# A change to a kernel

A Trainium2 kernel in raw Bass. Each change is traced through the code before it is run; then its result is given, and at the end why.

## The inputs

The reference program's inputs, by name, type and shape:

~~~text
L0_attn_hidden_states: float32 [4, 256, 512]
L0_attn_Wq: float32 [4096, 512]
L0_attn_Wk: float32 [1024, 512]
L0_attn_Wv: float32 [1024, 512]
L0_attn_Wo: float32 [512, 4096]
L0_attn_Wg: float32 [4096, 512]
L0_attn_Win: float32 [32, 512]
L0_attn_dt_bias: float32 [32]
L0_attn_A_log_bias: float32 [32]
L0_attn_gnorm_w: float32 [128]
L0_ffn_w_gate: float32 [1376, 512]
L0_ffn_w_up: float32 [1376, 512]
L0_ffn_w_down: float32 [512, 1376]
L0_c: float32 [4, 512]
L0_wmod: float32 [512, 3072]
~~~

## The kernel

This version passes the check below. Parts that the changes do not touch are left out, as marked.

~~~python
from contextlib import ExitStack
import concourse.bass as bass
from concourse import mybir
ALU = mybir.AluOpType
ACT = mybir.ActivationFunctionType
F32 = mybir.dt.float32
F32R = mybir.dt.float32r
P = 128
B, L, HID = 4, 256, 512
H, KVH, D = 32, 8, 128
CHUNK = 128
INTER = 1376
EPS = 1e-5
GRP = H // KVH
KT = HID // P
NT = B * L // P
CPB = L // CHUNK
IT = -(-INTER // P)
HALF = B * L // 2
assert CHUNK == P and D == P and CPB == 2 and HALF == 512 and GRP == 4 and NT == 8
# ... lines 21 to 33 stand in the diff
def split_lo(engine, lo, full, hi):
    return engine.tensor_tensor(lo, full, hi.bitcast(F32), ALU.subtract)
# ... lines 36 to 39 left out
def build(nc, x_in, cT_in, wmod_in, wq_in, wg_in, wkv_in, wo_in, win_in, rows_in, gnorm_in,
          wgu_in, wd_in, cst_in, out):
    modrow = nc.dram_tensor("modrow", (2, B * HID), F32, kind="Internal").ap()
    gT_dram = nc.dram_tensor("gT_dram", (H, B * L), F32, kind="Internal").ap()
    with ExitStack() as outer:
        def sb(name, shape, dt=F32):
            return outer.enter_context(nc.sbuf_tensor(name, shape, dt))
        cst = sb("cst", [P, C_TRI])
        x1 = sb("x1", [P, NT, HID])
        hT_hi = sb("hT_hi", [P, KT, B * L], F32R)
        hT_lo = sb("hT_lo", [P, KT, B * L], F32R)
# ... lines 51 to 74 stand in the diff
        self.ps = banks
        self.stats_done = sem("stats_done")
# ... lines 77 to 85 left out
    def vector_stats(self, dve, t):
        nc = self.nc
        nc.vector.bn_stats(self.stats[:, t], self.x1[:, t]).then_inc(self.stats_done, 1)
        dve.wait_ge(self.stats_done, t + 1)
        nc.vector.bn_aggr(self.mv[:, t], self.stats[:, t]).then_inc(self.mv_done, 1)
    def half(self, i):
        return slice(i * NT // 2, (i + 1) * NT // 2)
    def vector_var(self, dve, i):
        dve.wait_ge(self.mv_done, (i + 1) * NT // 2)
        self.nc.vector.tensor_scalar(self.var[:, self.half(i)], self.mv[:, self.half(i), 1], EPS, None,
                                     ALU.add).then_inc(self.var_done, 1)
    def scalar_rstd(self, act, i):
        nc, var = self.nc, self.var[:, self.half(i)]
        act.wait_ge(self.var_done, i + 1)
        nc.scalar.activation(var, var, ACT.Ln).then_inc(self.lnvar_done, 1)
        act.wait_ge(self.lnvar_done, i + 1)
        nc.scalar.activation(self.rstd[:, self.half(i)], var, ACT.Exp, scale=-0.5)\
            .then_inc(self.rstd_done, 1)
# ... lines 104 to 110 stand in the diff
        self.nc.vector.tensor_scalar(self.xn_of(t), self.x1[:, t], self.mv[:, t, 0:1],
                                     self.rstd[:, t:t + 1], ALU.subtract, ALU.mult)\
# ... lines 113 to 123 left out
    def scalar_modulate(self, act, t):
# ... lines 125 to 128 left out
        for k in range(KT):
            last = self.nc.scalar.activation(self.hf[:, t % 2, k], self.bank(t)[:, k], ACT.Identity,
                                             bias=self.shift[:, k, b:b + 1],
                                             scale=self.scale[:, k, b:b + 1])
        last.then_inc(self.hf_done, 1)
    def vector_split(self, dve, t, with_lo=True):
        hi, lo = self.hT_hi[:, :, t * P:(t + 1) * P], self.hT_lo[:, :, t * P:(t + 1) * P]
        dve.wait_ge(self.hf_done, t + 1)
        split_hi(self.nc.vector, hi, self.hf[:, t % 2]).then_inc(self.hi_done, 1)
        if with_lo:
            dve.wait_ge(self.hi_done, t + 1)
            split_lo(self.nc.vector, lo, self.hf[:, t % 2], hi).then_inc(self.lo_done, 1)
    def pool_split_lo(self, pool, t):
# ... lines 142 to 156 stand in the diff
        def ps(name):
            return ctx.enter_context(nc.psum_tensor(name, [P, HALF], F32))
        def sem(name):
            return ctx.enter_context(nc.semaphore(name))
        wq_hi, wq_lo = (sb(n, [P, GRP, KT, D], F32R) for n in ("wq_hi", "wq_lo"))
        wg_hi, wg_lo = (sb(n, [P, GRP, KT, D], F32R) for n in ("wg_hi", "wg_lo"))
# ... lines 163 to 165 left out
        raw_kv, raw_o = sb("raw_kv", [P, KT, 2 * D]), sb("raw_o", [P, GRP, HID])
        qT = sb("qT", [P, 2, GRP, HALF])
        sg = sb("sg", [P, 2, GRP, HALF])
        dec = sb("dec", [P, 2, GRP, CPB, CHUNK])
        kr = sb("kr", [P, 2, CPB, D])
# ... lines 171 to 174 left out
        vw = sb("vw", [P, GRP, D])
        state = sb("state", [P, GRP, D])
        prob = sb("prob", [P, GRP, CHUNK])
        sq, sq_hi, sq_lo = sb("sq", [P, HALF]), sb("sq_hi", [P, HALF], F32R), sb("sq_lo", [P, HALF], F32R)
        rms = sb("rms", [P, HALF])
        z = sb("z_att", [P, GRP, CHUNK])
        z_hi, z_lo = sb("z_hi", [P, GRP, CHUNK], F32R), sb("z_lo", [P, GRP, CHUNK], F32R)
        sig = sb("sig", [P, HALF])
# ... lines 183 to 187 left out
        ps_q, ps_g, ps_kv, ps_s, ps_y, ps_st, ps_ss, ps_o = (
            ps(n) for n in ("ps_q", "ps_gt", "ps_kv", "ps_s", "ps_y", "ps_st", "ps_ss", "ps_o"))
        silu_c = sb("silu_c", [P, KT * B])
        win, win_hi, win_lo = (w[:].rearrange("p (k h) -> p k h", k=KT) for w in (q_cos, sq_hi, sq_lo))
        rows = prob[:, 1, 0:2 * H].rearrange("p (r h) -> p r h", r=2)
# ... lines 193 to 199 left out
        hf = dec[:, 1].rearrange("p (s h) c i -> p s (h c) i", s=2)
        wmod = {SA: qT[:, 1], CA: sg[:, 1]}
        mod_rows = sg[0:B, 0, 0:2]
        ps_rows = {SA: ps_q[0:B], CA: ps_g[0:B]}
# ... lines 204 to 206 left out
        ps_zT = ps_gT = [ps_st, ps_ss]
        wmod[GA] = raw_o
        wmod[GB] = [raw_kv[:, 0:2].rearrange("p k d -> p (k d)"),
                    raw_kv[:, 2:4].rearrange("p k d -> p (k d)"),
                    raw_q[:].rearrange("p k d -> p (k d)"), raw_g[:].rearrange("p k d -> p (k d)")]
        wmod[SB], wmod[CB] = qT[:, 0], sg[:, 0]
# ... lines 213 to 222 stand in the diff
        sin_k = cst[:, C_SIN:C_SIN + L].rearrange("p (c d) -> p c d", c=CPB)
        wh_loaded = sem("wh_loaded")
# ... lines 225 to 239 left out
        st_ready = sem("st_ready")
        ss_ready = sem("ss_ready")
        o_ready = sem("o_ready")
# ... lines 243 to 249 left out
        sig_done = sem("sig_done")
        sg_done = sem("sg_done")
# ... lines 252 to 259 left out
        vw_done = sem("vw_done")
        qe_done = sem("qe_done")
        state_done = sem("state_done")
        prob_done = sem("prob_done")
        sq_done = sem("sq_done")
        sqhi_done = sem("sqhi_done")
        sqlo_done = sem("sqlo_done")
        zz_done = sem("zz_done")
        lnss_done = sem("lnss_done")
        rms_done = sem("rms_done")
        z_done = sem("z_done")
        zhi_done = sem("zhi_done")
        zlo_done = sem("zlo_done")
# ... lines 273 to 275 left out
        sums_done = sem("sums_done")
# ... lines 277 to 283 left out
        rows_ready = sem("rows_ready")
# ... lines 285 to 296 left out
        gT_copied = sem("gT_copied")
        gT_stored = sem("gT_stored")
# ... lines 299 to 316 stand in the diff
                if m == GB:
                    for k in range(KT):
                        sp.dma_start(wmod[m][k], wmod_in[m][:, k]).then_inc(mod_loaded[m], 16)
                else:
                    sp.dma_start(wmod[m][:], wmod_in[m]).then_inc(mod_loaded[m], 16)
            def load_head(g, j, first=False):
                if not first:
                    sp.wait_ge(wh_split, g * 4 + j)
# ... lines 325 to 356 left out
            def step(g, t, project, next_batch, next_group):
                if t % 2 == 0 and next_batch:
                    sp.wait_ge(prob_done, g * 8 + (t + 1))
# ... lines 360 to 362 left out
                if next_group and t == 1:
                    sp.wait_ge(wo_split, g + 2)
                    load_o(g + 1)
                if next_group and t == 2:
                    sp.wait_ge(kv_split, g + 1)
                    load_kv(g + 1)
                if not next_group and t == 1:
# ... lines 370 to 384 stand in the diff
            def q_block(g, t, first=False):
                half, j = (t // 4 + 1) % 2, t % 4
# ... lines 387 to 395 left out
            def g_block(g, t, k_from, k_to, first=False):
# ... lines 397 to 405 left out
            def kv_batch(g, b):
# ... lines 407 to 418 left out
            def k_turn(g, b):
                pe.wait_ge(kr_done, g * 4 + (b + 2))
                pe.wait_ge(v_done, g * 4 + (b + 2))
                for c in range(CPB):
                    last = nc.tensor.transpose(ps_kv[:, c * P:(c + 1) * P], kr[:, (b + 1) % 2, c], ident)
                last.then_inc(kt_ready, 1)
            def out_product(g, t):
# ... lines 426 to 435 left out
            def mod_row(m):
                pe.wait_ge(mod_loaded[m], 16 * KT if m == GB else 16)
                for k in range(KT):
                    last = nc.tensor.matmul(ps_rows[m], silu_c[:, k * B:(k + 1) * B], weights(m, k),
                                            start=k == 0, stop=k == KT - 1)
                last.then_inc(rows_ready, 1)
# ... lines 442 to 486 left out
            pe.wait_ge(norm.lo_done, NT // 2)
# ... lines 488 to 491 left out
            pe.wait_ge(norm.lo_done, NT)
            softplus_argument()
            q_block(0, -3)
            softplus_turn()
            g_block(0, -3, 0, KT)
            q_block(0, -2)
            g_block(0, -2, 0, KT)
            pe.wait_ge(ones_done, 1)
# ... lines 500 to 517 stand in the diff
                    for h in range(GRP):
                        nc.tensor.matmul(ps_y[:, h * P:(h + 1) * P], state[:, h], qe[:, b % 2, h],
                                         start=h == 0, stop=False)
# ... lines 521 to 552 stand in the diff
                act.wait_ge(q_ready, g * 8 + (t + 5))
                if not first:
                    act.wait_ge(rope_done, g * 8 + (t + 4))
                nc.scalar.activation(q_sin[0:64], ps_q[64:128, :], ACT.Copy)
                nc.scalar.activation(q_sin[64:128], ps_q[0:64, :], ACT.Copy).then_inc(swap_done, 1)
            def exp_gate(g, t):
                act.wait_ge(g_ready, g * 8 + (t + 5))
                nc.scalar.activation(sig[:], ps_g[:], ACT.Exp, scale=-1.0).then_inc(esig_done, 1)
            def sigmoid(g, t):
                act.wait_ge(cap_done, g * 8 + (t + 5))
                nc.scalar.activation(sig[:], sig[:], ACT.Ln, bias=1.0).then_inc(lsig_done, 1)
                act.wait_ge(lsig_done, g * 8 + (t + 5))
                nc.scalar.activation(sig[:], sig[:], ACT.Exp, scale=-1.0).then_inc(sig_done, 1)
            def exp_g(g, b):
                par = (b + 1) % 2
                act.wait_ge(dec_loaded, g * 64 + 16 * (b + 2))
                nc.scalar.activation(qe[:, par], dec[:, par, :, 1], ACT.Exp).then_inc(expg_done, 1)
            def decays(g, b):
# ... lines 571 to 579 left out
            def copy_v(g, b):
                act.wait_ge(kv_ready, g * 4 + (b + 2))
                nc.scalar.activation(v[:, (b + 1) % 2],
                                     ps_kv[:].rearrange("p (c d) -> p c d", c=CPB)[:, :, D:2 * D],
                                     ACT.Copy).then_inc(v_done, 1)
            def copy_kT(g, b):
                act.wait_ge(kt_ready, g * 4 + (b + 2))
                nc.scalar.activation(kT[:, (b + 1) % 2], ps_kv[:, 0:CPB * P], ACT.Copy)\
                    .then_inc(kT_done, 1)
# ... lines 589 to 606 left out
            for t in range(-4, 0):
# ... lines 608 to 611 left out
                if t == -2:
                    act.wait_ge(cum_ready, 1)
                    nc.scalar.activation(tok[:, :, 0], ps_z, ACT.Copy, scale=-1.0).then_inc(exp_done, 1)
                    for i in range(2):
                        act.wait_ge(gT_ready, i + 1)
                        nc.scalar.activation(gT[i], ps_gT[i][0:H], ACT.Copy).then_inc(gT_copied, 1)
                sigmoid(0, t)
                if t == -4:
                    copy_kT(0, -1)
                    for i in range(2):
                        act.wait_ge(zT_ready, i + 1)
                        nc.scalar.activation(zT[i], ps_zT[i][0:H], ACT.Copy).then_inc(zT_copied, 1)
                    act.wait_ge(chain, CHAIN_ABS)
                    nc.scalar.activation(za, za, ACT.Exp, scale=-1.0).then_inc(exp_done, 1)
                if t == -2:
                    act.wait_ge(chain, CHAIN_DIFF)
                    nc.scalar.activation(zs, zs, ACT.Exp).then_inc(exp_done, 1)
# ... lines 629 to 670 stand in the diff
                dve.wait_ge(wh_loaded, g * 128 + 32 * (j + 1))
                split_hi(nc.vector, wq_hi[:, j], raw_q[:])
                split_hi(nc.vector, wg_hi[:, j], raw_g[:]).then_inc(wh_hi_done, 1)
                dve.wait_ge(wh_hi_done, g * 4 + (j + 1))
                split_lo(nc.vector, wq_lo[:, j], raw_q[:], wq_hi[:, j])
                split_lo(nc.vector, wg_lo[:, j], raw_g[:], wg_hi[:, j]).then_inc(wh_split, 1)
            def split_kv(g):
                dve.wait_ge(kv_loaded, g * 16 + 16)
                split_hi(nc.vector, wkv_hi[:], raw_kv[:]).then_inc(kv_hi_done, 1)
                dve.wait_ge(kv_hi_done, g + 1)
                split_lo(nc.vector, wkv_lo[:], raw_kv[:], wkv_hi[:]).then_inc(kv_split, 1)
            def split_o_hi(g):
                dve.wait_ge(wo_loaded, g * 16 + 16)
                split_hi(nc.vector, wo_hi[:], raw_o[:]).then_inc(wo_hi_done, 1)
# ... lines 685 to 687 left out
            def copy_scalars(g, b, first=False):
# ... lines 689 to 694 left out
            def rotate_k(g, b):
# ... lines 696 to 705 left out
            def rotate_q_cos(g, t):
                dve.wait_ge(swap_done, g * 8 + (t + 5))
                nc.vector.tensor_tensor(q_cos[:].rearrange("p (b i) -> p b i", b=2),
                                        ps_q[:].rearrange("p (b i) -> p b i", b=2), cosT, ALU.mult)\
                    .then_inc(qcos_done, 1)
            def rotate_q_add(g, t):
                half, j = (t // 4 + 1) % 2, t % 4
                dve.wait_ge(qcos_done, g * 8 + (t + 5))
                dve.wait_ge(qsin_done, g * 8 + (t + 5))
                nc.vector.tensor_tensor(qT[:, half, j], q_cos[:], q_sin[:], ALU.add)\
                    .then_inc(rope_done, 1)
            def cap(g, t):
                dve.wait_ge(esig_done, g * 8 + (t + 5))
                nc.vector.tensor_scalar(sig[:], sig[:], EXP_CAP, None, ALU.min).then_inc(cap_done, 1)
            def gate(g, t):
                half, j = (t // 4 + 1) % 2, t % 4
                dve.wait_ge(sig_done, g * 8 + (t + 5))
                nc.vector.scalar_tensor_tensor(sg[:, half, j], ps_g[:], gnorm[:], sig[:],
                                               ALU.mult, ALU.mult).then_inc(sg_done, 1)
            def add_out(g, t):
                dve.wait_ge(o_ready, g * 8 + (t + 1))
                nc.vector.tensor_tensor(x1[:, (t - 1) % NT], x1[:, (t - 1) % NT], ps_o[:], ALU.add)\
                    .then_inc(sums_done, 1)
# ... lines 729 to 755 left out
            def decay_rates():
                nc.vector.scalar_tensor_tensor(zq, zq, 1.0, zs, ALU.add, ALU.mult).then_inc(chain, 1)
# ... lines 758 to 763 left out
                nc.vector.scalar_tensor_tensor(gdec, tok[:, :, 1], -1.0,
                                               rate.unsqueeze(1).broadcast_to([P, NT, H]),
                                               ALU.mult, ALU.mult).then_inc(chain, 1)
            def chunk_end():
                dve.wait_ge(cum_ready, 1)
                dve.wait_ge(exp_done, 2)
                nc.vector.tensor_tensor(zs, ps_glast, tok[:, :, 0], ALU.add).then_inc(chain, 1)
# ... lines 771 to 791 stand in the diff
            nc.vector.reciprocal(silu_c[:], sig_c).then_inc(siluc_done, 1)
            dve.wait_ge(siluc_done, 2)
            nc.vector.tensor_tensor(silu_c[:], silu_c[:], cT, ALU.mult).then_inc(siluc_done, 1)
            for half in range(2):
# ... lines 796 to 799 left out
                if half == 1:
                    dve.wait_ge(mod_turned, 1)
                    nc.vector.tensor_copy(modT[:, 0], ps_modT[:, 0]).then_inc(modT_done, 1)
# ... lines 803 to 818 left out
            for t in range(-4, 0):
# ... lines 820 to 835 left out
                if t == -3:
                    softplus_series(1)
                    decay_rates()
                    split_head(0, 3)
                if t == -2:
                    chunk_end()
# ... lines 842 to 849 stand in the diff
                    last = nc.vector.scalar_tensor_tensor(
# ... lines 851 to 892 stand in the diff
        @block.gpsimd
        def _(pool):
            def mask(g, b):
                cells = dec[:, (b + 1) % 2].rearrange("p h c i -> p (h c) i")
                pool.wait_ge(expg_done, g * 4 + (b + 2))
                nc.gpsimd.tensor_tensor(cells, cells,
                                        future[:].unsqueeze(1).broadcast_to([P, GRP * CPB, CHUNK]),
                                        ALU.add).then_inc(mask_done, 1)
            def rotate_q_sin(g, t):
                pool.wait_ge(swap_done, g * 8 + (t + 5))
                q2 = q_sin[:].rearrange("p (b i) -> p b i", b=2)
                nc.gpsimd.tensor_tensor(q2, q2, sinT, ALU.mult).then_inc(qsin_done, 1)
# ... lines 905 to 931 left out
            for t in range(-4, 0):
                rotate_q_sin(0, t)
                if t == -4:
                    pool.wait_ge(norm.turned, NT)
                    nc.gpsimd.memset(x1[:], 0.0).then_inc(zeros_done, 1)
# ... lines 937 to 940 left out
            def step(g, t, project, next_batch, next_group):
                b, c = t // 2, t % 2
                if project:
                    rotate_q_sin(g, t)
                if c == 1 and next_batch:
                    weigh_v(g, b)
# ... lines 947 to 954 stand in the diff
        a_hi, a_lo = sb2("a_hi", [P, IT, B * L], F32R), sb2("a_lo", [P, IT, B * L], F32R)
        EARLY = 6
        raw_d = sb2("raw_d", [P, EARLY, HID])
        grow = sb2("grow", [P, B, HID])
        d_loaded = both.enter_context(nc.semaphore("d_loaded"))
        gb_loaded = both.enter_context(nc.semaphore("gb_loaded"))
        with ExitStack() as ctx:
            def sb(name, shape, dt=F32):
# ... lines 963 to 982 stand in the diff
            up_ready = sem("up_ready")
# ... lines 984 to 987 left out
            block = ctx.enter_context(nc.Block())
            def inner_tiles(engine, step):
                step(0, 0, 0, True, True)
                with engine.Fori(0, (IT - 3) // 2) as i:
                    step(i, 2, 1, True, True)
# ... lines 993 to 1013 stand in the diff
                def step(i, per, k, prefetch, next_split):
                    if prefetch:
                        sp.wait_ge(w_split, i * per + (k + 1))
                        load_w(i, per, k + 2, k % 2)
                inner_tiles(sp, step)
            @block.tensor
            def _(pe):
# ... lines 1021 to 1030 left out
                def step(i, per, k, prefetch, next_split):
                    pe.wait_ge(w_split, i * per + (k + 1))
                    for half in range(2):
                        if k == 0:
                            pe.wait_ge(norm.lo_done, (half + 1) * NT // 2)
                        else:
                            pe.wait_ge(prod_done, i * (2 * per) + (2 * k - 1 + half))
                        product(ps_g[half], k % 2, half, 0, gate_ready)
                        product(ps_u[half], k % 2, half, 1, up_ready)
# ... lines 1040 to 1047 stand in the diff
                    for half in range(2):
                        at = i * (2 * per) + (2 * k + half + 1)
# ... lines 1050 to 1055 left out
                        nc.scalar.activation(
                            a_hi[:, bass.ds(i * per + k, 1), half * HALF:(half + 1) * HALF],
                            prod[:, half].unsqueeze(1), ACT.Copy).then_inc(ahi_done, 1)
                inner_tiles(act, step)
            @block.vector
            def _(dve):
                def split_w(i, per, k):
                    s = k % 2
                    count = 16 * (k // 2 + 1)
                    dve.wait_ge(w_loaded[s], i * (8 * per) + count)
# ... lines 1066 to 1086 stand in the diff
                    for half in range(2):
                        at = i * (2 * per) + (2 * k + half + 1)
                        dve.wait_ge(silu_done, at)
                        dve.wait_ge(up_ready, at)
                        nc.vector.tensor_tensor(prod[:, half], ps_u[half][:], prod[:, half], ALU.mult)\
# ... lines 1092 to 1098 left out
        with ExitStack() as ctx:
            def sb(name, shape, dt=F32):
                return ctx.enter_context(nc.sbuf_tensor(name, shape, dt))
            def sem(name):
                return ctx.enter_context(nc.semaphore(name))
# ... lines 1104 to 1116 left out
            block = ctx.enter_context(nc.Block())
# ... lines 1118 to 1124 left out
            def _(act):
                act.wait_ge(d_loaded, 16)
                for k in range(IT):
                    if k == EARLY:
                        act.wait_ge(d2_loaded, 16)
                    nc.scalar.activation(d_hi(k), raw_tile(k), ACT.Copy).then_inc(dhi_done, 1)
# ... lines 1131 to 1218 left out
~~~

## The check

Each version is built for the chip and then run in the instruction-level simulator with its race detector on. The run must end, and the outputs must be finite and agree with the reference within bounds. A version can fail by a data race, a semaphore race, a deadlock, NaN or inf, wrong values, a read of memory that it has not written, or a refusal by the build. The simulator fills memory that was never written with NaN and refuses most reads of bytes that still belong to an earlier tile. The race detector takes semaphore waits and drains, with what follows from them, as order. Queue order serves between TensorE's matmuls and transposes, except in the row-tile case below; on another engine it does not order a compute instruction's write after an earlier compute instruction's read, whatever the distance. It also counts as data races, when nothing orders them, two engines on one PSUM bank and 32-partition quadrant, reads included; two matmuls from different row tiles of one tiling mode into one bank and quadrant; and two Pool instructions in which different Q7 cores both read or both write the same 16 partitions, the cores being counted from each operand's start partition. A wait on an engine's compute instruction covers its earlier compute instructions. Most reads of SBUF or PSUM bytes last written under another tensor's name are refused, padding included.

## Change 1, to the kernel above

~~~diff
--- before.py
+++ after.py
@@ -21,13 +21,14 @@
 C_ID, C_COST, C_SINT, C_COS, C_SIN, C_TRI, C_END = 0, 128, 384, 640, 896, 1152, 1280
 EXP_CAP = 1e18
 MASKED = -1e30
+POOL_TILES = 6
 SERIES, INNER = (13, 11, 9, 7, 5, 3), 3
 CHAIN_ABS = 3
 CHAIN_SQUARE = CHAIN_ABS + 4
 CHAIN_G = CHAIN_SQUARE + 1 + len(SERIES) + 4
 CHAIN_DIFF = CHAIN_G + 1
 CHAIN_END = CHAIN_DIFF + 1
-GUARD_END = 8
+GUARD_END = 4
 SA, CA, GA, SB, CB, GB = range(6)
 def split_hi(engine, hi, full):
     return engine.tensor_copy(hi, full)
@@ -51,24 +52,24 @@
         tok = sb("tok", [P, NT, 3, H])
         modT = sb("modT", [P, 4, KT, B])
         gnorm = sb("gnorm", [P, 1])
+        norm_rows = [sb("stats", [P, NT, 6]), sb("mv", [P, NT, 2]), sb("var", [P, NT]),
+                     sb("rstd", [P, NT])]
         ident = cst[:, C_ID:C_ID + P]
         block_attention(nc, cst, x1, hT_hi, hT_lo, tok, modT, gnorm, ident, modrow, gT_dram,
                         x_in, cT_in, wmod_in, wq_in, wg_in, wkv_in, wo_in, win_in, rows_in,
-                        gnorm_in, cst_in)
-        block_ffn(nc, x1, hT_hi, hT_lo, modT, ident, modrow, x_in, wgu_in, wd_in, out)
+                        gnorm_in, cst_in, norm_rows)
+        block_ffn(nc, x1, hT_hi, hT_lo, modT, ident, modrow, wgu_in, wd_in, out, norm_rows)
 class Norm:
-    def __init__(self, ctx, nc, tag, x1, hT_hi, hT_lo, shift, scale, ident, banks,
-                 in_place, hf):
+    def __init__(self, ctx, nc, tag, rows, x1, hT_hi, hT_lo, shift, scale, ident, banks,
+                 in_place, hf, rows_given=False):
         def sb(name, shape, dt=F32):
             return ctx.enter_context(nc.sbuf_tensor(name + tag, shape, dt))
         def sem(name):
             return ctx.enter_context(nc.semaphore(name + tag))
         self.nc, self.x1, self.hT_hi, self.hT_lo = nc, x1, hT_hi, hT_lo
         self.shift, self.scale, self.ident = shift, scale, ident
-        self.stats = sb("stats", [P, NT, 6])
-        self.mv = sb("mv", [P, NT, 2])
-        self.var = sb("var", [P, NT])
-        self.rstd = sb("rstd", [P, NT])
+        self.stats, self.mv, self.var, self.rstd = rows
+        self.rows_given = rows_given
         self.in_place = in_place
         self.xn = x1 if in_place else sb("xn", [P, 2, HID])
         self.hf = hf
@@ -104,7 +105,7 @@
     def xn_of(self, t):
         return self.xn[:, t if self.in_place else t % 2]
     def vector_normalise(self, dve, t):
-        if t % (NT // 2) == 0:
+        if t % (NT // 2) == 0 and not self.rows_given:
             dve.wait_ge(self.rstd_done, t // (NT // 2) + 1)
         if t >= 2 and not self.in_place:
             dve.wait_ge(self.turned, t - 1)
@@ -142,15 +143,9 @@
         hi, lo = self.hT_hi[:, :, t * P:(t + 1) * P], self.hT_lo[:, :, t * P:(t + 1) * P]
         pool.wait_ge(self.hi_done, t + 1)
         split_lo(self.nc.gpsimd, lo, self.hf[:, t % 2], hi).then_inc(self.lo_done, 1)
-    def vector_all(self, dve):
-        for t in range(NT + 1):
-            if t < NT:
-                self.vector_normalise(dve, t)
-            if t >= 1:
-                self.vector_split(dve, t - 1)
 def block_attention(nc, cst, x1, hT_hi, hT_lo, tok, modT, gnorm, ident, modrow, gT_dram,
                     x_in, cT_in, wmod_in, wq_in, wg_in, wkv_in, wo_in, win_in, rows_in,
-                    gnorm_in, cst_in):
+                    gnorm_in, cst_in, norm_rows):
     with ExitStack() as ctx:
         def sb(name, shape, dt=F32):
             return ctx.enter_context(nc.sbuf_tensor(name, shape, dt))
@@ -213,10 +208,12 @@
         late_rows = dec[0:B, 0].rearrange("p h c i -> p (h c i)")\
             .rearrange("p (m n) -> p m n", m=2)
         gates, gmag = [q_cos[0:B], q_sin[0:B]], sig[0:B]
-        ps_rows.update({GA: ps_q[0:B], GB: ps_g[0:B], SB: ps_kv[0:B], CB: ps_st[0:B]})
-        ps_late_modT = ps_q[:, 0:2 * KT * B].rearrange("p (m k b) -> p m k b", m=2, k=KT)
-        norm = Norm(ctx, nc, "1", x1, hT_hi, hT_lo, modT[:, 0], modT[:, 1], ident,
+        ps_rows.update({GA: ps_q[0:B], GB: ps_g[0:B], SB: ps_kv[0:B], CB: ps_q[0:B]})
+        ps_late_modT = ps_g[:, 0:2 * KT * B].rearrange("p (m k b) -> p m k b", m=2, k=KT)
+        grow, x_again = raw_o, [qT[:, 0], sg[:, 0]]
+        norm = Norm(ctx, nc, "1", norm_rows, x1, hT_hi, hT_lo, modT[:, 0], modT[:, 1], ident,
                     [ps_s, ps_y, ps_st, ps_ss], True, hf)
+        norm2 = Norm(ctx, nc, "2", norm_rows, x1, None, None, None, None, None, None, True, None)
         cosT = cst[:, C_COST:C_COST + L].unsqueeze(1).broadcast_to([P, 2, L])
         sinT = cst[:, C_SINT:C_SINT + L].unsqueeze(1).broadcast_to([P, 2, L])
         cos_k = cst[:, C_COS:C_COS + L].rearrange("p (c d) -> p c d", c=CPB)
@@ -299,18 +296,36 @@
         gates_ready = sem("gates_ready")
         guard = sem("guard")
         rows_stored = sem("rows_stored")
+        ga_loaded = sem("ga_loaded")
+        xa_loaded = [sem(f"xa_loaded{i}") for i in range(2)]
+        scaled = [sem(f"scaled_{n}") for n in ("pool", "dve")]
+        residual = [sem(f"residual_{n}") for n in ("pool", "dve")]
         block = ctx.enter_context(nc.Block())
         def rows_of(t):
             return slice(t % 4 * P, t % 4 * P + P)
         def group_slice(g, b, size):
             g = g + 1 if b == B - 1 else g
             return bass.ds(g * size, size)
-        def groups(engine, step):
+        def groups(engine, step, tail):
             with engine.Fori(0, KVH - 1) as g:
                 for t in range(NT):
                     step(g, t, True, True, True)
             for t in range(NT):
-                step(KVH - 1, t, t < 4, t < NT - 2, False)
+                if t < 4:
+                    step(KVH - 1, t, True, True, False)
+                else:
+                    tail(KVH - 1, t)
+        def add_residual(engine, queue, who, tiles):
+            for t in tiles:
+                n = t if who == 0 else t - POOL_TILES
+                queue.wait_ge(ga_loaded, 16)
+                engine.tensor_tensor(x1[:, t], x1[:, t], grow[:, t // CPB], ALU.mult)\
+                    .then_inc(scaled[who], 1)
+                queue.wait_ge(scaled[who], n + 1)
+                queue.wait_ge(xa_loaded[t // 4], 16)
+                engine.tensor_tensor(x1[:, t], x1[:, t],
+                                     x_again[t // 4][:, t % 4], ALU.add)\
+                    .then_inc(residual[who], 1)
         @block.sync
         def _(sp):
             def load_mod(m):
@@ -370,15 +385,26 @@
                     sp.wait_ge(wo_split, KVH + 1)
                     load_mod(GA)
                     load_mod(GB)
-                if not next_group and t == 4:
+            def tail(g, t):
+                if t == 4:
+                    step(g, t, False, True, False)
                     sp.wait_ge(zz_done, g * 8 + 4)
                     load_mod(SB)
                     load_mod(CB)
-            groups(sp, step)
-            sp.wait_ge(guard, GUARD_END)
+            groups(sp, step, tail)
             for i in range(2):
+                sp.wait_ge(guard, GUARD_END * (i + 1))
                 sp.dma_start(modrow[i].rearrange("(b n) -> b n", b=B), gates[i])\
                     .then_inc(rows_stored, 16)
+                if i == 0:
+                    sp.wait_ge(rows_stored, 16)
+                    sp.dma_start(grow[:].rearrange("p b n -> p (b n)"),
+                                 modrow[0].partition_broadcast(P)).then_inc(ga_loaded, 16)
+            for i in range(2):
+                sp.wait_ge(rows_ready, 5 + i)
+                a = i * NT // 2
+                sp.dma_start(x_again[i], x_in[a:a + NT // 2].rearrange("t p n -> p t n"))\
+                    .then_inc(xa_loaded[i], 16)
             sp.wait_ge(rows_stored, 32)
         @block.tensor
         def _(pe):
@@ -500,18 +526,15 @@
             cumulative()
             q_block(0, -1)
             g_block(0, -1, 0, KT)
-            def step(g, t, project, next_batch, next_group):
+            def scores(g, t):
                 b, c, half = t // 2, t % 2, t // 4
                 pe.wait_ge(kT_done, g * 4 + (b + 1))
                 pe.wait_ge(rope_done, g * 8 + (4 * half + 4))
                 nc.tensor.matmul(ps_s[:].rearrange("p (h i) -> p h i", h=GRP),
                                  kT[:, b % 2, c * P:(c + 1) * P], qT[:, half, :, rows_of(t)],
                                  start=True, stop=True).then_inc(s_ready, 1)
-                if project:
-                    q_block(g, t)
-                out_product(g, t)
-                if c == 1 and next_batch:
-                    k_turn(g, b)
+            def y_product(g, t):
+                b, c = t // 2, t % 2
                 if c == 1:
                     pe.wait_ge(qe_done, g * 4 + (b + 1))
                     pe.wait_ge(state_done, g * 4 + (b + 1))
@@ -521,32 +544,67 @@
                 pe.wait_ge(prob_done, g * 8 + (t + 1))
                 nc.tensor.matmul(ps_y[:].rearrange("p (h i) -> p h i", h=GRP), v[:, b % 2, c], prob[:],
                                  start=c == 0, stop=True).then_inc(y_ready, 1)
-                if c == 0:
-                    pe.wait_ge(vw_done, g * 4 + (b + 1))
-                    nc.tensor.matmul(ps_st[:].rearrange("p (h e) -> p h e", h=GRP), kr[:, b % 2, 0],
-                                     vw[:], start=True, stop=True).then_inc(st_ready, 1)
-                if project:
-                    g_block(g, t, 0, KT - 1)
-                if not next_group and t == 5:
-                    mod_row(GA)
-                    mod_row(GB)
-                if not next_group and t == 6:
-                    mod_row(SB)
-                    pe.wait_ge(state_done, KVH * B)
-                    mod_row(CB)
+            def chunk_state(g, b):
+                pe.wait_ge(vw_done, g * 4 + (b + 1))
+                nc.tensor.matmul(ps_st[:].rearrange("p (h e) -> p h e", h=GRP), kr[:, b % 2, 0],
+                                 vw[:], start=True, stop=True).then_inc(st_ready, 1)
+            def square_sum(g, t):
                 pe.wait_ge(sqhi_done, g * 8 + (t + 1))
                 nc.tensor.matmul(ps_ss[:], ones[:], sq_hi[:], start=True, stop=False)
                 pe.wait_ge(sqlo_done, g * 8 + (t + 1))
                 nc.tensor.matmul(ps_ss[:], ones[:], sq_lo[:], start=False, stop=True)\
                     .then_inc(ss_ready, 1)
+            def step(g, t, project, next_batch, next_group):
+                b, c = t // 2, t % 2
+                scores(g, t)
+                if project:
+                    q_block(g, t)
+                out_product(g, t)
+                if c == 1 and next_batch:
+                    k_turn(g, b)
+                y_product(g, t)
+                if c == 0:
+                    chunk_state(g, b)
+                if project:
+                    g_block(g, t, 0, KT - 1)
+                square_sum(g, t)
                 if project:
                     g_block(g, t, KT - 1, KT)
                 if c == 0 and next_batch:
                     kv_batch(g, b)
-            groups(pe, step)
+            def tail(g, t):
+                b, c = t // 2, t % 2
+                if t == 4:
+                    scores(g, t)
+                    mod_row(GA)
+                    out_product(g, t)
+                if t == 5:
+                    k_turn(g, b)
+                if c == 1:
+                    pe.wait_ge(prob_done, g * 8 + (t + 1))
+                y_product(g, t)
+                if c == 0:
+                    chunk_state(g, b)
+                if t < NT - 1:
+                    scores(g, t + 1)
+                if t == 4:
+                    kv_batch(g, b)
+                else:
+                    pe.wait_ge(lnss_done, g * 8 + t)
+                square_sum(g, t)
+                if t > 4:
+                    out_product(g, t)
+                if t == 5:
+                    mod_row(GB)
+                if t == 6:
+                    mod_row(SB)
+                    pe.wait_ge(guard, 2)
+                    mod_row(CB)
+                if t == 7:
+                    pe.wait_ge(guard, GUARD_END + 2)
+                    mod_turn(ps_late_modT, late_rows, 4)
+            groups(pe, step, tail)
             out_product(KVH - 1, NT)
-            pe.wait_ge(guard, 2)
-            mod_turn(ps_late_modT, late_rows, 4)
         @block.scalar
         def _(act):
             def swap(g, t, first=False):
@@ -629,42 +687,62 @@
             exp_g(0, -1)
             decays(0, -1)
             act.wait_ge(ones_done, 1)
-            def step(g, t, project, next_batch, next_group):
-                b, c = t // 2, t % 2
-                if project:
-                    swap(g, t)
-                if c == 1 and next_batch:
-                    decays(g, b)
+            def squares(g, t):
                 act.wait_ge(y_ready, g * 8 + (t + 1))
                 nc.scalar.activation(sq[:], ps_y[:], ACT.Square).then_inc(sq_done, 1)
                 nc.scalar.activation(sq_hi[:], ps_y[:], ACT.Square).then_inc(sqhi_done, 1)
-                if c == 0:
-                    act.wait_ge(st_ready, g * 4 + (b + 1))
-                    nc.scalar.activation(state[:].rearrange("p h e -> p (h e)"), ps_st[:], ACT.Copy)\
-                        .then_inc(state_done, 1)
-                if c == 0 and next_batch:
-                    exp_g(g, b)
-                if c == 1 and next_batch:
-                    copy_kT(g, b)
+            def copy_state(g, b):
+                act.wait_ge(st_ready, g * 4 + (b + 1))
+                nc.scalar.activation(state[:].rearrange("p h e -> p (h e)"), ps_st[:], ACT.Copy)\
+                    .then_inc(state_done, 1)
+            def inverse_rms(g, t):
                 act.wait_ge(ss_ready, g * 8 + (t + 1))
                 nc.scalar.activation(rms[:], ps_ss[:], ACT.Ln, bias=eps_col[:], scale=1.0 / D)\
                     .then_inc(lnss_done, 1)
                 act.wait_ge(lnss_done, g * 8 + (t + 1))
                 nc.scalar.activation(rms[:], rms[:], ACT.Exp, scale=-0.5).then_inc(rms_done, 1)
-                if project:
-                    exp_gate(g, t)
+            def split_z_hi(g, t):
                 act.wait_ge(z_done, g * 8 + (t + 1))
                 nc.scalar.activation(z_hi[:], z[:], ACT.Copy).then_inc(zhi_done, 1)
-                if project:
-                    sigmoid(g, t)
-                if c == 0 and next_batch:
+            def step(g, t, project, next_batch, next_group):
+                b, c = t // 2, t % 2
+                swap(g, t)
+                if c == 1:
+                    decays(g, b)
+                squares(g, t)
+                if c == 0:
+                    copy_state(g, b)
+                    exp_g(g, b)
+                else:
+                    copy_kT(g, b)
+                inverse_rms(g, t)
+                exp_gate(g, t)
+                split_z_hi(g, t)
+                sigmoid(g, t)
+                if c == 0:
                     copy_v(g, b)
-                if not next_group and t == 6:
+            def tail(g, t):
+                b, c = t // 2, t % 2
+                if t == 5:
+                    decays(g, b)
+                    copy_kT(g, b)
+                squares(g, t)
+                if c == 0:
+                    copy_state(g, b)
+                if t == 4:
+                    copy_v(g, b)
+                    exp_g(g, b)
+                inverse_rms(g, t)
+                act.wait_ge(o_ready, g * 8 + (t + 1))
+                split_z_hi(g, t)
+                if t == 6:
                     for i, m in enumerate((SB, CB)):
                         act.wait_ge(rows_ready, 5 + i)
                         nc.scalar.activation(late_rows[:, i], ps_rows[m], ACT.Copy)\
                             .then_inc(rows_copied, 1)
-            groups(act, step)
+            groups(act, step, tail)
+            norm2.scalar_rstd(act, 0)
+            norm2.scalar_rstd(act, 1)
         @block.vector
         def _(dve):
             def split_head(g, j):
@@ -771,21 +849,22 @@
             def state_weight():
                 dve.wait_ge(exp_done, 3)
                 nc.vector.tensor_tensor(tok[:, :, 2], zs, tok[:, :, 1], ALU.mult).then_inc(chain, 1)
-            def guard_gates():
-                dve.wait_ge(rows_ready, 4)
-                ga_gb = (ps_rows[GA], ps_rows[GB])
-                for i, row in enumerate(ga_gb):
-                    nc.vector.tensor_scalar(gmag, row, -1.0, None, ALU.mult).then_inc(guard, 1)
-                    dve.wait_ge(guard, 4 * i + 1)
-                    nc.vector.tensor_tensor(gmag, gmag, row, ALU.max)
-                    nc.vector.tensor_scalar(gates[i], row, 0.0, 2.0, ALU.is_ge, ALU.mult)\
-                        .then_inc(guard, 1)
-                    dve.wait_ge(guard, 4 * i + 2)
-                    nc.vector.tensor_scalar(gates[i], gates[i], -1.0, None, ALU.add).then_inc(guard, 1)
-                    dve.wait_ge(guard, 4 * i + 3)
-                    nc.vector.scalar_tensor_tensor(gates[i], gmag, 0.25, gates[i], ALU.max, ALU.mult)\
-                        .then_inc(guard, 1)
-                    dve.wait_ge(guard, 4 * i + 4)
+            def guard_gate(i):
+                row = ps_rows[(GA, GB)[i]]
+                dve.wait_ge(rows_ready, 3 + i)
+                if i == 0:
+                    dve.wait_ge(sg_done, H * 2)
+                else:
+                    dve.wait_ge(guard, GUARD_END)
+                nc.vector.tensor_scalar(gmag, row, -1.0, None, ALU.mult).then_inc(guard, 1)
+                dve.wait_ge(guard, GUARD_END * i + 1)
+                nc.vector.tensor_tensor(gmag, gmag, row, ALU.max)
+                nc.vector.tensor_scalar(gates[i], row, 0.0, 2.0, ALU.is_ge, ALU.mult).then_inc(guard, 1)
+                dve.wait_ge(guard, GUARD_END * i + 2)
+                nc.vector.tensor_scalar(gates[i], gates[i], -1.0, None, ALU.add).then_inc(guard, 1)
+                dve.wait_ge(guard, GUARD_END * i + 3)
+                nc.vector.scalar_tensor_tensor(gates[i], gmag, 0.25, gates[i], ALU.max, ALU.mult)\
+                    .then_inc(guard, 1)
             dve.wait_ge(sigc_done, 1)
             nc.vector.tensor_scalar(sig_c, sig_c, 1.0, None, ALU.add).then_inc(siluc_done, 1)
             dve.wait_ge(siluc_done, 1)
@@ -842,8 +921,8 @@
             state_weight()
             copy_scalars(0, -1, True)
             dve.wait_ge(zeros_done, 1)
-            def step(g, t, project, next_batch, next_group):
-                b, c, half = t // 2, t % 2, t // 4
+            def probabilities(g, t):
+                b, c = t // 2, t % 2
                 dve.wait_ge(s_ready, g * 8 + (t + 1))
                 dve.wait_ge(dec_done, g * 4 + (b + 1))
                 for h in range(GRP):
@@ -851,42 +930,84 @@
                         prob[:, h], ps_s[:, h * P:(h + 1) * P], scal[:, t, 1, h:h + 1],
                         dec[:, b % 2, h, c], ALU.mult, ALU.mult)
                 last.then_inc(prob_done, 1)
-                if c == 1 and next_batch:
+            def gated_y(g, t, early=False):
+                half = t // 4
+                dve.wait_ge(sqhi_done, g * 8 + (t + 1))
+                split_lo(nc.vector, sq_lo[:], sq[:], sq_hi[:]).then_inc(sqlo_done, 1)
+                if early:
+                    dve.wait_ge(zlo_done, g * 8 + (t + 1))
+                dve.wait_ge(sg_done, g * 8 + (4 * half + 4))
+                nc.vector.tensor_tensor(z[:], ps_y[:].rearrange("p (h i) -> p h i", h=GRP),
+                                        sg[:, half, :, rows_of(t)], ALU.mult).then_inc(zz_done, 1)
+            def normed_z(g, t):
+                dve.wait_ge(zz_done, g * 8 + (t + 1))
+                dve.wait_ge(rms_done, g * 8 + (t + 1))
+                nc.vector.tensor_tensor(z[:], z[:], rms[:].rearrange("p (h i) -> p h i", h=GRP),
+                                        ALU.mult).then_inc(z_done, 1)
+            def split_z_lo(g, t):
+                dve.wait_ge(zhi_done, g * 8 + (t + 2))
+                split_lo(nc.vector, z_lo[:], z[:], z_hi[:]).then_inc(zlo_done, 1)
+            def step(g, t, project, next_batch, next_group):
+                b, c = t // 2, t % 2
+                probabilities(g, t)
+                if c == 1:
                     rotate_k(g, b)
-                if project:
-                    rotate_q_cos(g, t)
+                rotate_q_cos(g, t)
                 if next_group and 1 <= t <= GRP:
                     split_head(g + 1, t - 1)
                 if next_group and t == GRP + 1:
                     split_kv(g + 1)
-                if project:
-                    rotate_q_add(g, t)
+                rotate_q_add(g, t)
                 add_out(g, t)
-                dve.wait_ge(sqhi_done, g * 8 + (t + 1))
-                split_lo(nc.vector, sq_lo[:], sq[:], sq_hi[:]).then_inc(sqlo_done, 1)
-                dve.wait_ge(sg_done, g * 8 + (4 * half + 4))
-                nc.vector.tensor_tensor(z[:], ps_y[:].rearrange("p (h i) -> p h i", h=GRP),
-                                        sg[:, half, :, rows_of(t)], ALU.mult).then_inc(zz_done, 1)
-                if c == 0 and next_batch:
+                gated_y(g, t)
+                if c == 0:
                     copy_scalars(g, b)
                 if t == 0:
                     split_o_hi(g)
-                dve.wait_ge(zz_done, g * 8 + (t + 1))
-                dve.wait_ge(rms_done, g * 8 + (t + 1))
-                nc.vector.tensor_tensor(z[:], z[:], rms[:].rearrange("p (h i) -> p h i", h=GRP),
-                                        ALU.mult).then_inc(z_done, 1)
-                if project:
-                    cap(g, t)
-                dve.wait_ge(zhi_done, g * 8 + (t + 2))
-                split_lo(nc.vector, z_lo[:], z[:], z_hi[:]).then_inc(zlo_done, 1)
+                normed_z(g, t)
+                cap(g, t)
+                split_z_lo(g, t)
                 if t == 0:
                     split_o_lo(g)
-                if project:
-                    gate(g, t)
-                if not next_group and t == 6:
-                    guard_gates()
-            groups(dve, step)
+                gate(g, t)
+            def tail(g, t):
+                b, c = t // 2, t % 2
+                if t == 4:
+                    probabilities(g, t)
+                    add_out(g, t)
+                    guard_gate(0)
+                if t == 5:
+                    rotate_k(g, b)
+                gated_y(g, t, True)
+                if t == 4:
+                    copy_scalars(g, b)
+                if t < NT - 1:
+                    probabilities(g, t + 1)
+                normed_z(g, t)
+                if t > 4:
+                    add_out(g, t)
+                split_z_lo(g, t)
+                if t == 5:
+                    guard_gate(1)
+                if t == 7:
+                    for tile in range(NT // 2):
+                        stats_of(tile)
+                    norm2.vector_var(dve, 0)
+            def stats_of(tile):
+                if tile < POOL_TILES:
+                    dve.wait_ge(residual[0], tile + 1)
+                else:
+                    dve.wait_ge(residual[1], tile - POOL_TILES + 1)
+                norm2.vector_stats(dve, tile)
+            groups(dve, step, tail)
+            add_residual(nc.vector, dve, 1, range(POOL_TILES, NT - 1))
+            for tile in range(NT // 2, NT - 1):
+                stats_of(tile)
             add_out(KVH - 1, NT)
+            dve.wait_ge(sums_done, KVH * NT + 1)
+            add_residual(nc.vector, dve, 1, range(NT - 1, NT))
+            stats_of(NT - 1)
+            norm2.vector_var(dve, 1)
             dve.wait_ge(mod_turned, 2)
             nc.vector.tensor_copy(modT[:, 2], ps_late_modT[:, 0])
             nc.vector.tensor_scalar(modT[:, 3], ps_late_modT[:, 1], 1.0, None, ALU.add)
@@ -947,8 +1068,14 @@
                     weigh_q(g, b)
                 if c == 0 and next_batch:
                     mask(g, b)
-            groups(pool, step)
-def block_ffn(nc, x1, hT_hi, hT_lo, modT, ident, modrow, x_in, wgu_in, wd_in, out):
+            def tail(g, t):
+                if t < NT - 2:
+                    step(g, t, False, True, False)
+            groups(pool, step, tail)
+            for t in range(POOL_TILES):
+                pool.wait_ge(sums_done, KVH * NT - (NT - 1) + t + 1)
+                add_residual(nc.gpsimd, pool, 0, [t])
+def block_ffn(nc, x1, hT_hi, hT_lo, modT, ident, modrow, wgu_in, wd_in, out, norm_rows):
     with ExitStack() as both:
         def sb2(name, shape, dt=F32):
             return both.enter_context(nc.sbuf_tensor(name, shape, dt))
@@ -963,20 +1090,15 @@
                 return ctx.enter_context(nc.sbuf_tensor(name, shape, dt))
             def sem(name):
                 return ctx.enter_context(nc.semaphore(name))
-            xt = sb("xt", [P, 2, HID])
             raw = sb("raw_gu", [P, 2, KT, 2 * P])
             w_hi, w_lo = sb("wgu_hi", [P, 2, KT, 2 * P], F32R), sb("wgu_lo", [P, 2, KT, 2 * P], F32R)
             prod = sb("prod", [P, 2, HALF])
-            norm = Norm(ctx, nc, "2", x1, hT_hi, hT_lo, modT[:, 2], modT[:, 3], ident,
+            norm = Norm(ctx, nc, "2b", norm_rows, x1, hT_hi, hT_lo, modT[:, 2], modT[:, 3], ident,
                         [ctx.enter_context(nc.psum_tensor(f"ps_ln{i}", [P, HID], F32))
-                         for i in range(2)], False, sb("hf", [P, 2, KT, P]))
+                         for i in range(4)], False, sb("hf", [P, 2, KT, P]), True)
             ps_g = [ctx.enter_context(nc.psum_tensor(f"ps_fg{i}", [P, HALF], F32)) for i in range(2)]
             ps_u = [ctx.enter_context(nc.psum_tensor(f"ps_fu{i}", [P, HALF], F32)) for i in range(2)]
-            ga_loaded = sem("ga_loaded")
-            xt_loaded = [sem(f"xt_loaded{i}") for i in range(2)]
             w_loaded = [sem(f"wgu_loaded{i}") for i in range(2)]
-            scaled = sem("scaled")
-            residual = sem("residual")
             whi_done = sem("whi_done")
             w_split = sem("w_split")
             gate_ready = sem("gate_ready")
@@ -993,21 +1115,17 @@
                     step(i, 2, 2, True, True)
                 step(0, 0, IT - 2, False, True)
                 step(0, 0, IT - 1, False, False)
+            @block.gpsimd
+            def _(pool):
+                for t in range(NT):
+                    norm.pool_split_lo(pool, t)
             @block.sync
             def _(sp):
                 def load_w(i, per, k, parity):
                     sp.dma_start(raw[:, parity], wgu_in[bass.ds(i * per + k, 1)]
                                  .rearrange("o p k n -> (o p) k n")).then_inc(w_loaded[parity], 16)
-                sp.dma_start(grow[:].rearrange("p b n -> p (b n)"), modrow[0].partition_broadcast(P))\
-                    .then_inc(ga_loaded, 16)
-                for t in range(NT):
-                    if t >= 2:
-                        sp.wait_ge(residual, t - 1)
-                    sp.dma_start(xt[:, t % 2], x_in[t]).then_inc(xt_loaded[t % 2], 16)
-                    if t == 1:
-                        load_w(0, 0, 0, 0)
-                        load_w(0, 0, 1, 1)
-                sp.wait_ge(scaled, NT)
+                load_w(0, 0, 0, 0)
+                load_w(0, 0, 1, 1)
                 sp.dma_start(grow[:].rearrange("p b n -> p (b n)"), modrow[1].partition_broadcast(P))\
                     .then_inc(gb_loaded, 16)
                 sp.dma_start(raw_d[:], wd_in[0:EARLY].rearrange("k p n -> p k n")).then_inc(d_loaded, 16)
@@ -1040,8 +1158,6 @@
                 inner_tiles(pe, step)
             @block.scalar
             def _(act):
-                norm.scalar_rstd(act, 0)
-                norm.scalar_rstd(act, 1)
                 for t in range(NT):
                     norm.scalar_modulate(act, t)
                 def step(i, per, k, prefetch, next_split):
@@ -1066,21 +1182,14 @@
                     split_hi(nc.vector, w_hi[:, s], raw[:, s]).then_inc(whi_done, 1)
                     dve.wait_ge(whi_done, i * per + (k + 1))
                     split_lo(nc.vector, w_lo[:, s], raw[:, s], w_hi[:, s]).then_inc(w_split, 1)
-                dve.wait_ge(ga_loaded, 16)
+                norm.vector_normalise(dve, 0)
+                norm.vector_normalise(dve, 1)
                 for t in range(NT):
-                    nc.vector.tensor_tensor(x1[:, t], x1[:, t], grow[:, t // CPB], ALU.mult)\
-                        .then_inc(scaled, 1)
-                for t in range(NT):
-                    dve.wait_ge(scaled, t + 1)
-                    dve.wait_ge(xt_loaded[t % 2], 16 * (t // 2 + 1))
-                    nc.vector.tensor_tensor(x1[:, t], x1[:, t], xt[:, t % 2], ALU.add)\
-                        .then_inc(residual, 1)
-                    dve.wait_ge(residual, t + 1)
-                    norm.vector_stats(dve, t)
-                norm.vector_var(dve, 0)
-                norm.vector_var(dve, 1)
-                split_w(0, 0, 0)
-                norm.vector_all(dve)
+                    norm.vector_split(dve, t, False)
+                    if t + 2 < NT:
+                        norm.vector_normalise(dve, t + 2)
+                    if t == 2:
+                        split_w(0, 0, 0)
                 def step(i, per, k, prefetch, next_split):
                     if next_split:
                         split_w(i, per, k + 1)
~~~

### Trace

1. Hunks in order.
   - Constants: `POOL_TILES = 6`, `GUARD_END = 4`.
   - `stats/mv/var/rstd` move to the outer scope as `norm_rows`; `Norm` gains `rows_given`; `vector_all` goes.
   - Attention setup: CB's row moves from `ps_st` to `ps_q`, late modT from `ps_q` to `ps_g`. `grow` aliases `raw_o`, `x_again` aliases `qT[:, 0]` and `sg[:, 0]`, and a second Norm "2" and new semaphores appear.
   - `groups` runs t=4..7 of the last group through `tail`. SP stores and reloads the gate row and loads x again.
   - PE, ACT, DVE and Pool each get a tail, reordered on PE, ACT and DVE; `add_residual` runs on Pool (tiles 0..5) and DVE (6, 7).
   - FFN: `xt` and the residual loops go, four `ps_ln` banks appear, and Pool makes the lo halves.

2. Flags. Before, t=0..3 of the last group had project and next_batch true; the new step passes the same. t=4,5 had next_batch only. Pool's `if t < NT - 2` gives `step(g,t,False,True,False)` for both. SP's t=4 does its `step` with next_batch, and t=5 has no even-t load. ACT and DVE dropped flags that were always true at t<4.

3. PSUM row banks. Is `ps_q` free for `mod_row(GA)` at PE t=4? `scores(g,4)` first waits `rope_done` g*8+8, which is `rotate_q_add` of t=3, after `rotate_q_cos` and `swap`. It is free. GB writes `ps_g` at t=5; `square_sum(4)` waited `sqlo_done`, issued by DVE after `guard_gate(0)`, which waited `sg_done` 64, the t=3 gate. SB writes `ps_kv` at t=6; `scores(g,6)` waited `kT_done` g*4+4, the last reader. CB overwrites GA's row after `guard` 2: increment 2 sits on the is_ge instruction, which comes after max and is the last reader. Late modT overwrites GB's row after `guard` 6, the same point in round two.

4. Guard chain. `guard_gate(0)` makes 1..4, `guard_gate(1)` 5..8. `gmag` is reused only after `guard` 4, which covers the last read. `q_cos`, `q_sin` and `sig` were last read before `sg_done` 64, awaited by DVE itself. `rotate_k(2)` now runs between the two gates; its temporaries are in left-out lines, so whether it touches `q_cos` is not visible.

5. `ps_y` on an odd trip. PE writes the state products before `prob_done` inside `y_product`, and `out_product` no longer precedes them. Does DVE's `gated_y(4)` still read? The tail adds `pe.wait_ge(prob_done, g * 8 + (t + 1))`; at t=5 this is 62, `probabilities(5)`, issued after `gated_y(4)`. At t=7, the same holds with 64; at t=6, an even trip, the `prob_done` wait inside `y_product` is for 63. ACT's read is covered by `sqhi_done` in `square_sum(t-1)`.

6. `prob`, `ps_s`, `ps_ss`. `probabilities(t+1)` follows `gated_y(t)`, whose `sqhi_done` rests on `y_ready(t)`, so PE has read `prob`. `scores(t+1)` writes `ps_s` after `prob_done(t)`. `square_sum(5)` waits `lnss_done` g*8+5, the Ln of t=4; for t=4, `out_product(g,4)` has the z chain of t=3 behind it.

7. z buffers. Non-early `gated_y` had `add_out`'s `o_ready` before it. The tail waits `zlo_done` g*8+t+1. `split_z_lo` waits `zhi_done` g*8+t+2, so the counts carry a base of one, and t+1 names `split_z_lo(t-1)`. ACT may write `z_hi(t)` only after `out_product(t)` has read `z_hi(t-1)`; `act.wait_ge(o_ready, g * 8 + (t + 1))` says that. `z_lo` follows `zhi_done`.

8. Cycle search at t=5. DVE starts with `rotate_k`, needing kv_batch(2), issued by PE in t=4. PE `k_turn` needs kr and v_done, and ACT made `copy_v` in t=4. ACT copies kT, then waits `y_ready(5)`. PE has `prob_done` 62 from DVE t=4 and `state_done` from ACT t=4. PE `scores(6)` needs kT, then `square_sum(5)` needs DVE `gated_y(5)`, issued before `probabilities(6)`. PE `out_product(5)` needs `zlo(4)`. DVE then does `normed_z(5)`, `add_out(5)`, and `guard_gate(1)` for row 4, which follows on PE. No circle. At t=6, ACT waits rows 5 and 6; PE issues both after `out_product(6)`, needing the SB and CB loads, issued after `zz_done` g*8+4, and for CB `guard` 2. At t=7, rows_copied 4 comes from ACT's t=6.

9. Alias loads. SB and CB weights enter `qT[:, 0]` and `sg[:, 0]` after `zz_done` g*8+4, the last reader of half 0. `x_again[i]` is loaded after `rows_ready` 5 and 6, when PE has read those weights. `grow` overwrites `raw_o` after `guard` 4, hence after GA's matmuls, and `rows_stored` 16 precedes the reload of `modrow[0]` while only one store has been issued. `late_rows` lies in `dec[:, 0]`, last read by `probabilities(5)`; ACT writes it after z_done(6). The names read are the names written.

10. Residual counts. Tile t receives its last sum in `add_out(7,t+1)`, sums_done 56+t+2 = 58+t. Pool waits 64-7+t+1 = 58+t: equal. Pool needs `xa_loaded`, behind `guard` 8, from DVE t=5; DVE blocks on `residual[0]` only from t=7 on, after its z_lo. No deadlock.

11. DVE same-engine read after write. Tile 6 is summed at `add_out(7,7)` and multiplied later with no sums wait. Is it ordered? `vector_stats(0)` lies between and waits its own `stats_done`, covering earlier DVE work. Tile 7 has `wait_ge(sums_done, 65)`. For tile 6, n=0, and tile 7, n=1; scaled and residual reach 1 and 2, matching `tile - POOL_TILES + 1`. Stats go 0..3, 4..6, 7, so `stats_done` t+1 is exact; `mv_done` 4 and 8 serve the variances.

12. Legality. Pool operands are [128,512] F32 in SBUF, start partition 0, so each Q7 core keeps its own partitions. x_in[a:a+4] rearranged matches [128,4,512].

13. FFN. PSUM: 4+2+2 = 8 banks. DVE normalises 0 and 1, then split 0, normalise 2 (turned 1), and so on; `turned` t-1 protects `xn`. Pool's lo waits `hi_done`; PE's `lo_done` wait covers both. The hf reuse wait and `bank(t)` are left out; the attention norm already uses four banks. Mean and rstd come from the earlier block under the same tensor names. `xt` frees 4 KiB; the last block gains 320 bytes, and its total cannot be formed.

14. Weighing. No printed line gives a fault. The riskiest access is the early state product into `ps_y` at odd t, closed by the added `prob_done` wait. What remains are the unseen temporaries of `rotate_k`, the hf wait and the last block's space. The forecast is that the version passes.

Verdict before the run: it passes the check (chance of passing: 80 in 100).

### Result

The version passed the check.

## Why change 1 passed

A near version failed with a data race:

~~~text
RaceCondition: Single-core race (core 0)
WRITE(sig) without proper synchronization with prior op READ(sig) which is DVE instruction #1172, but this WRITE is only synchronized with DVE instructions through #1171.
Prior Instruction I-2806 : DVE TensorScalarPtr wait:S[sig_done]>=64 out=[dt.float32@sg_set+3584:[[4096, 128], [1, 512]]] in=[dt.float32@ps_gt_set:[[512, 128], [1, 512]], dt.float32@gnorm_set:[[1, 128], [1, 1]], dt.float32@sig_set:[[512, 128], [1, 512]]] op0=AluOpType.mult reverse0=False op1=AluOpType.mult reverse1=False apply_transpose=False is_tensor_scalar_addr=False is_scalar_tensor_tensor=True is_tensor_tensor_scan=False negate_second_output=False  update:S[sg_done]++1
[cut]
~~~

From that version to this one:

~~~diff
--- before.py
+++ after.py
@@ -853,4 +853,8 @@
                 row = ps_rows[(GA, GB)[i]]
                 dve.wait_ge(rows_ready, 3 + i)
+                if i == 0:
+                    dve.wait_ge(sg_done, H * 2)
+                else:
+                    dve.wait_ge(guard, GUARD_END)
                 nc.vector.tensor_scalar(gmag, row, -1.0, None, ALU.mult).then_inc(guard, 1)
                 dve.wait_ge(guard, GUARD_END * i + 1)
@@ -927,8 +931,10 @@
                         dec[:, b % 2, h, c], ALU.mult, ALU.mult)
                 last.then_inc(prob_done, 1)
-            def gated_y(g, t):
+            def gated_y(g, t, early=False):
                 half = t // 4
                 dve.wait_ge(sqhi_done, g * 8 + (t + 1))
                 split_lo(nc.vector, sq_lo[:], sq[:], sq_hi[:]).then_inc(sqlo_done, 1)
+                if early:
+                    dve.wait_ge(zlo_done, g * 8 + (t + 1))
                 dve.wait_ge(sg_done, g * 8 + (4 * half + 4))
                 nc.vector.tensor_tensor(z[:], ps_y[:].rearrange("p (h i) -> p h i", h=GRP),
@@ -973,5 +979,5 @@
                 if t == 5:
                     rotate_k(g, b)
-                gated_y(g, t)
+                gated_y(g, t, True)
                 if t == 4:
                     copy_scalars(g, b)
~~~

The new tail moves the guarding of the GA row from t=6 to t=4 and that of the GB row to t=5. Between `gate(g, 3)` and `guard_gate(0)` DVE now issues only `probabilities(g, 4)` and `add_out(g, 4)`. `guard_gate(0)` writes `gmag`, which is `sig[0:B]`, and `gate` reads `sig[:]` and increments `sg_done`. Both run on DVE. By the check's rule, queue order there does not order a write after an earlier read, so a wait is needed.

The near version had only `rows_ready` before the write. Its message names the prior reader, the op with `update:S[sg_done]++1` that waited `sig_done` 64, and says the WRITE was synchronized through #1171 only. The writer is cut from the message; the first `nc.vector.tensor_scalar(gmag, row, ...)` is the likely one. `add_out(g, t)` before it waits `o_ready`, whose chain likely reaches the preceding `split_z_lo` but not `gate`.

`dve.wait_ge(sg_done, H * 2)` closes it: H * 2 = 64, and the gate of t=3 in group 7 brings the count to 7*8+8 = 64. `gates[0]` and `gates[1]` reuse `q_cos` and `q_sin`, whose readers at t=3 stand earlier in the same chain. For i=1, `dve.wait_ge(guard, GUARD_END)` covers the last read of `gmag`.

In the old kernel `guard_gates()` ran at t=6, after the `sg_done` wait for g*8+8 in the z product. Whether the near version would harm a chip was not run.

The trace in hindsight. The forecast was right. Steps 3 and 4 met the race that the near version reported: step 3 notes that `guard_gate(0)` "waited `sg_done` 64", and step 4 closes `q_cos`, `q_sin` and `sig` with it and the second use of `gmag` with `guard` 4. Step 14 ranked the `ps_y` write as riskiest, while the near run broke on `sig`. Step 4 left the temporaries of `rotate_k` open, step 7 inferred the base of one for `zlo_done` from the `zhi_done` count with the prologue left out, and step 13 left the reuse of `hf` and the space of the last block open. The pass settles these for the check: no race, no stall and no refusal came from them.

To carry over. When work that reuses a buffer as scratch is moved earlier on VectorE, find the buffer's last reader on that same engine and check that a wait or an explicit drain before the first write covers that reader itself, a wait by the reader's own increment or that of a later compute instruction of the engine, not only the instruction ahead of it.
